# A change to a kernel

A Trainium2 kernel in raw Bass. Each change is traced through the code before it is run; then its result is given, and at the end why.

## The inputs

From the reference program:

~~~python
kernel_name = 'mk_cond_resid_d2_seqx_r4_488e15'
~~~

The reference program's inputs, by name, type and shape:

~~~text
x: float32 [4, 512, 256]
cond_1024: float32 [4, 256]
L0_cond_base_up: float32 [256, 256]
L0_cond_base_down: float32 [256, 256]
L0_cond_ln_gamma: float32 [256]
L0_cond_ln_beta: float32 [256]
L0_cond_W1: float32 [256, 256]
L0_cond_bias1: float32 [256]
L0_cond_W2: float32 [256, 8192]
L0_cond_bias2: float32 [8192]
L1_cond_Wx: float32 [256, 256]
L1_cond_Wh: float32 [256, 256]
L1_cond_b: float32 [256]
~~~

## The kernel

This version passes the check below. Parts that the changes do not touch are left out, as marked.

~~~python
from contextlib import ExitStack
import concourse.bass as bass
from concourse import mybir
F32 = mybir.dt.float32
BF16 = mybir.dt.bfloat16
ALU = mybir.AluOpType
ACT = mybir.ActivationFunctionType
AX = mybir.AxisListType
P = 128
RANK = 8
LN_EPS = 1e-5
TS = 16
PAIR = 2 * TS
NPART = 3
def adaptive_lowrank_then_recurrence(nc, x, cond, base_up, base_down, ln_gamma, ln_beta, W1, bias1, W2,
                                     bias2, Wx, Wh, b_rnn, out):
    B, T, D = x.shape
    K2 = D // P
    NTYPE = 4
    A1, B1, A2, B2 = range(NTYPE)
    Q = B * RANK
# ... lines 22 to 32 stand in the diff
    assert B * PAIR == P
    assert Q == 32 and K2 == 2 and D == 256 and T == 512 and NCH == 4
    with ExitStack() as ctx:
        def sb(name, shape, dt=F32):
            return ctx.enter_context(nc.sbuf_tensor(name, shape, dt))
        def sem(name):
            return ctx.enter_context(nc.semaphore(name))
        bank = [ctx.enter_context(nc.psum_tensor(f"bank{i}", [P, 512], F32)) for i in range(8)]
        cond_sb = sb("cond_sb", [B, D])
        gamma_sb = sb("gamma_sb", [B, D])
# ... lines 43 to 49 stand in the diff
        down_sb = sb("down_sb", [P, K2, D])
        wx_sb = sb("wx_sb", [P, K2, D])
        wh_sb = sb("wh_sb", [P, K2, D])
        b_rows = sb("b_rows", [NPART, D])
        zeros = sb("zeros", [P, P])
        ident = sb("ident", [P, P])
# ... lines 56 to 62 stand in the diff
        std = sb("std", [B, 1])
        rstd = sb("rstd", [B, 1])
        cn = sb("cn", [B, D])
        eps_sb = sb("eps_sb", [B, 1])
        cT = sb("cT", [P, K2, B])
# ... lines 68 to 79 stand in the diff
        xT = sb("xT", [P, K2, B, T])
        u_sb = sb("u_sb", [P, B, P])
        v_sb = sb("v_sb", [Q, 2, B, HQ])
        mid0 = sb("mid0", [P, K2, B, P])
        mid_fill = sb("mid_fill", [P, K2, P])
        x2T = sb("x2T", [P, K2, T * B])
        whp = [sb(f"whp{i}", [P, K2, D], BF16) for i in range(NPART)]
        wxp = [sb(f"wxp{i}", [P, K2, D], BF16) for i in range(NPART)]
        wres = sb("wres", [P, 2, K2, D])
        b_part = sb("b_part", [NPART, 2, D], BF16)
        b_res = sb("b_res", [NPART, 2, D])
        b3 = sb("b3", [NPART, NPART, D])
        b3h = sb("b3h", [P, D], BF16)
        xp = [sb(f"xp{i}", [P, K2, TC], BF16) for i in range(NPART)]
        x_res = sb("x_res", [P, K2, TC])
        h_ring = w2_sb[:, :, A2:].rearrange("p k j n -> p k (j n)")[:, :, 0:RING * W].rearrange(
# ... lines 96 to 99 left out
        y_sb = sb("y_sb", [P, K2, B, PAIR])
        o_sb = sb("o_sb", [P, D])
# ... lines 102 to 104 left out
        ld_cond = sem("ld_cond")
        ld_gb = sem("ld_gb")
        ld_w1 = sem("ld_w1")
        ld_bias2 = sem("ld_bias2")
# ... lines 109 to 119 stand in the diff
        std_ready = sem("std_ready")
        cn_ready = sem("cn_ready")
        condT_ready = sem("condT_ready")
        cT_psum = sem("cT_psum")
# ... lines 124 to 127 left out
        tr_ready = sem("tr_ready")
        tr_moved = sem("tr_moved")
        upT_psum = sem("upT_psum")
# ... lines 131 to 136 stand in the diff
        b1T_ready = sem("b1T_ready")
        u_psum = sem("u_psum")
        u_ready = sem("u_ready")
        v_psum = sem("v_psum")
        v_ready = sem("v_ready")
        mid_psum = sem("mid_psum")
        mid_ready = sem("mid_ready")
        up_psum = sem("up_psum")
        x2_first = sem("x2_first")
        x2_rest = sem("x2_rest")
        a2m_ready = sem("a2m_ready")
        b1m_ready = sem("b1m_ready")
        low_psum = sem("low_psum")
        low_moved = sem("low_moved")
        rows_psum = sem("rows_psum")
        rows_moved = sem("rows_moved")
        fmid_psum = sem("fmid_psum")
        fmid_ready = sem("fmid_ready")
        fup_psum = sem("fup_psum")
        x2_fill = sem("x2_fill")
# ... lines 157 to 168 left out
        y_ready = sem("y_ready")
        yT_ready = sem("yT_ready")
        o_ready = sem("o_ready")
# ... lines 172 to 199 stand in the diff
            for pair in range(NPAIR):
                body(pair, pair == 0, pair == NPAIR - 1)
        @block.sync
        def _(sp):
            w2v = W2.rearrange("(k p) (j n) -> k p j n", p=P, j=NTYPE)
            def load_x(n):
# ... lines 206 to 215 stand in the diff
            sp.dma_start(wx_sb[:], Wx.rearrange("(k p) n -> p k n", p=P)).then_inc(ld_rnn, 16)
            sp.dma_start(wh_sb[:], Wh.rearrange("(k p) n -> p k n", p=P)).then_inc(ld_rnn, 16)
            load_w2(1)
            for n in range(1, NTT):
                load_x(n)
            def write_pair(done_pair):
                sp.wait_ge(o_ready, done_pair + 1)
                for b in range(B):
                    sp.dma_start(out[b, bass.ds(done_pair * PAIR, PAIR), :],
                                 o_sb[PAIR * b:PAIR * (b + 1), :]).then_inc(out_done, 16)
            def output(pair, first, last):
                if not first:
                    write_pair(pair - 1)
                if last:
                    write_pair(pair)
            over_pairs(output)
            sp.wait_ge(out_done, 16 * B * NPAIR)
        @block.gpsimd
        def _(pool):
            nc.gpsimd.memset(zeros[:], 0.0).then_inc(pool_step, 1)
            nc.gpsimd.memset(ones[:], 1.0).then_inc(const_ready, 1)
            nc.gpsimd.memset(b3h[:], 0.0).then_inc(pool_step, 1)
            nc.gpsimd.memset(eps_sb[:], LN_EPS).then_inc(const_ready, 1)
            pool.wait_ge(pool_step, 2)
            nc.gpsimd.affine_select(out=ident[:], in_=zeros[:], compare_op=ALU.not_equal, fill=1.0, base=0,
                                    pattern=[[-1, P]], channel_multiplier=1).then_inc(const_ready, 1)
            nc.gpsimd.affine_select(out=sel3[:].rearrange("p q r -> p (q r)"), in_=zeros[:],
                                    compare_op=ALU.not_equal, fill=1.0, base=0,
# ... lines 244 to 251 stand in the diff
                ins.then_inc(pool_step, 1)
                pool.wait_ge(pool_step, count[0])
            def parts(src, dst):
                then_wait(nc.gpsimd.tensor_copy(dst[0][:], src[:]))
                then_wait(nc.gpsimd.tensor_tensor(wres[:, 0], src[:], dst[0][:], ALU.subtract))
                then_wait(nc.gpsimd.tensor_copy(dst[1][:], wres[:, 0]))
                then_wait(nc.gpsimd.tensor_tensor(wres[:, 1], wres[:, 0], dst[1][:], ALU.subtract))
                return nc.gpsimd.tensor_copy(dst[2][:], wres[:, 1])
# ... lines 260 to 267 left out
            row = ident[0:NPART, 0:NPART]
            then_wait(nc.gpsimd.tensor_scalar(b3[:, 0], b_part[:, 0], row[:, 0:1], None, ALU.mult))
            then_wait(nc.gpsimd.tensor_scalar(b3[:, 1], b_part[:, 1], row[:, 1:2], None, ALU.mult))
            then_wait(nc.gpsimd.tensor_scalar(b3[:, 2], b_res[:, 1], row[:, 2:3], None, ALU.mult))
            then_wait(nc.gpsimd.tensor_tensor(b3[:, 0], b3[:, 0], b3[:, 1], ALU.add))
            nc.gpsimd.tensor_tensor(b3h[0:NPART], b3[:, 0], b3[:, 2], ALU.add).then_inc(bp_ready, 1)
            pool.wait_ge(ld_rnn, 32)
# ... lines 275 to 294 stand in the diff
            for m in range(K2):
                nc.scalar.copy(h_start[:, m, 0:B], bank[7][:, B * m:B * (m + 1)]).then_inc(h_ready, 1)
            for k in range(K2):
                act.wait_ge(tr_ready, k + 1)
                nc.scalar.copy(xT[:, k, :, 0:P], bank[6 - k][:].rearrange("p (b t) -> p b t", b=B)).then_inc(
                    tr_moved, 1)
            act.wait_ge(hpre_ready, 1)
            act.wait_ge(ld_w1, 32)
            for m in range(K2):
                nc.scalar.activation(gT[:, m, :], bank[7][:, 32 + B * m:32 + B * (m + 1)], ACT.Gelu,
# ... lines 305 to 316 stand in the diff
                nc.scalar.copy(xp[0][:], x2T[:, :, bass.ds(col0, TC)]).then_inc(xp1_ready, 1)
            def x_part2(tile_no):
                act.wait_ge(xr_ready, tile_no + 1)
                nc.scalar.copy(xp[1][:], x_res[:]).then_inc(xp2_ready, 1)
            act.wait_ge(x2_first, K2)
            x_part1(0)
            x_part2(0)
            def move_rows(done_pair):
                act.wait_ge(yT_ready, K2 * (done_pair + 1))
# ... lines 326 to 337 stand in the diff
                for s in range(PAIR):
                    tile, i = 2 * pair + s // TS, s % TS
                    for m in range(K2):
                        act.wait_ge(z_ready, 2 * PAIR * pair + 2 * s + m + 1)
                        zt = zbank(s // TS, s % 2, m)[:, B * (s % TS // 2):B * (s % TS // 2 + 1)]
                        nc.scalar.activation(h_ring[:, m, slot(pair, s), 0:B], zt, ACT.Tanh).then_inc(h_ready, 1)
                    if not (last and s >= TS):
                        if i == 0:
                            if tile + 1 in REST:
                                act.wait_ge(x2_rest, REST[tile + 1])
                            if (tile + 1) % (P // TS) == 0:
                                act.wait_ge(x2_fill, B * K2 * ((tile + 1) // (P // TS)))
                            if tile > 2:
                                act.wait_ge(y_ready, tile - 2)
                            x_part1((PAIR * pair + TS * (s // TS + 1)) * B)
                        if i == 1:
# ... lines 354 to 362 stand in the diff
            over_pairs(states)
        @block.vector
        def _(dve):
            steps = [0]
            def then_wait(ins):
                steps[0] += 1
                ins.then_inc(dve_step, 1)
# ... lines 370 to 375 left out
            then_wait(nc.vector.tensor_scalar(cn[:], cond_sb[:], mv[:, 0:1], rstd[:], ALU.subtract, ALU.mult))
            dve.wait_ge(ld_gb, 32)
            then_wait(nc.vector.tensor_tensor(cn[:], cn[:], gamma_sb[:], ALU.mult))
            nc.vector.tensor_tensor(cn[:], cn[:], beta_sb[:], ALU.add).then_inc(cn_ready, 1)
            dve.wait_ge(const_ready, 4)
            nc.vector.tensor_reduce(rmask[:], sel3[:].rearrange("p q r -> p r q"), AX.X, ALU.add)
            then_wait(nc.vector.tensor_reduce(bmask[:], sel3[:].rearrange("p (j b) r -> p b j r", b=B), AX.XY,
                                              ALU.add))
            dve.wait_ge(cT_psum, 1)
            nc.vector.tensor_copy(cT[:].rearrange("p k b -> p (k b)"),
# ... lines 386 to 421 stand in the diff
            def x_res1(tile_no, col0):
                dve.wait_ge(xp1_ready, tile_no + 1)
                nc.vector.tensor_tensor(x_res[:], x2T[:, :, bass.ds(col0, TC)], xp[0][:],
                                        ALU.subtract).then_inc(xr_ready, 1)
            def x_part3(tile_no):
                dve.wait_ge(xp2_ready, tile_no + 1)
                nc.vector.tensor_tensor(xp[2][:], x_res[:], xp[1][:], ALU.subtract).then_inc(xp3_ready, 1)
            dve.wait_ge(x2_first, K2)
            x_res1(0, 0)
            x_part3(0)
            def output_sum(p, col0, in_pair):
                if p == 0 and not (isinstance(in_pair, int) and in_pair == 0):
                    dve.wait_ge(yT_ready, K2 * in_pair)
                for k in range(K2):
                    last = nc.vector.tensor_tensor(
                        y_sb[:, k, :, TS * p:TS * (p + 1)],
                        x2T[:, k, bass.ds(col0, TC)].rearrange("p (t b) -> p b t", b=B),
# ... lines 439 to 474 stand in the diff
                    q = s % 2
                    tile, i = 2 * pair + s // TS, s % TS
                    for k in range(K2):
                        dve.wait_ge(h_ready, 2 * PAIR * pair + 2 * s + k + 1)
# ... lines 479 to 481 left out
                    for k in range(K2):
                        dve.wait_ge(r_ready, 2 * PAIR * pair + 2 * s + k + 1)
                        nc.vector.tensor_tensor(l_ring[:, k, q, 0:B], r_ring[:, k, q, 0:B], r_hi[:, k, q, 0:B],
                                                ALU.subtract).then_inc(l_ready, 1)
                    if not (last and s >= TS):
                        if i == 1:
                            x_res1(tile + 1, (PAIR * pair + TS * (s // TS + 1)) * B)
                        if i == 2:
                            x_part3(tile + 1)
                    if s == SUMS and not first:
                        output_sum(1, (PAIR * pair - TS) * B, pair - 1)
                    if s == TS + SUMS:
# ... lines 494 to 505 stand in the diff
            over_pairs(residues)
        @block.tensor
        def _(pe):
            zeros_h = zeros[:].bitcast(BF16)
            pe.wait_ge(pool_step, 1)
            for _ in range(WARM):
                nc.tensor.matmul(bank[0][:, 0:D], zeros_h[:, 0:P], zeros_h[:, 0:D], start=True, stop=True)
            pe.wait_ge(const_ready, 4)
            pe.wait_ge(ld_cond, 16)
            for k in range(K2):
# ... lines 516 to 524 stand in the diff
                for b in range(B):
                    last = nc.tensor.transpose(bank[6 - k][:, P * b:P * (b + 1)], x_sb[:, b, 0, P * k:P * (k + 1)],
                                               ident[:])
                last.then_inc(tr_ready, 1)
            def base_down_product(m, k):
                pe.wait_ge(tr_moved, k + 1)
                nc.tensor.matmul(columns(bank[4 + m][:]), down_sb[:, k, P * m:P * (m + 1)], xT[:, k, :, 0:P],
                                 start=(k == 0), stop=False, skip_group_check=True)
# ... lines 533 to 570 stand in the diff
                last = nc.tensor.transpose(bank[7][:, 16 + B * k:16 + B * (k + 1)], cn[:, P * k:P * (k + 1)],
                                           ident[0:B, 0:B])
            last.then_inc(cT_psum, 1)
            pe.wait_ge(ld_down, 16)
            base_down_product(0, 0)
            pe.wait_ge(ld_w1, 32)
            pe.wait_ge(cT_ready, 1)
            for m in range(K2):
                for k in range(K2):
# ... lines 580 to 628 stand in the diff
                if halves[0] == 0 and pairs[0] == (0, 0):
                    nc.tensor.matmul(zb, b3h[:, P * m:P * (m + 1)], ones[:], start=True, stop=False,
                                     skip_group_check=True)
                for k in halves:
                    for w, v in pairs:
# ... lines 634 to 639 stand in the diff
                    if not (isinstance(done_pair, int) and done_pair == 0):
# ... lines 641 to 688 stand in the diff
                last.then_inc(rows_psum, 1)
            def recurrence(pair, first, last):
                for s in range(PAIR):
                    p, q = s // TS, s % 2
                    tile, i = 2 * pair + p, s % TS
                    col0 = B * (s % TS // 2)
                    done = 2 * PAIR * pair + 2 * s
                    def product(part, k, m, rhs, stop=False):
                        n = B if stop else W
                        return nc.tensor.matmul(zbank(p, q, m)[:, col0:col0 + n], whp[part][:, k, P * m:P * (m + 1)],
                                                rhs[:, 0:n],
                                                start=False, stop=stop, skip_group_check=True)
                    for k in range(K2):
                        pe.wait_ge(h_ready, done + k + 1)
# ... lines 703 to 705 left out
                    pe.wait_ge(r_ready, done + 1)
# ... lines 707 to 709 left out
                    pe.wait_ge(r_ready, done + 2)
                    for part in range(2):
                        product(part, 1, 0, r_hi[:, 1, q, :])
                    pe.wait_ge(l_ready, done + 1)
                    product(0, 0, 0, l_ring[:, 0, q, :])
                    pe.wait_ge(l_ready, done + 2)
                    product(0, 1, 0, l_ring[:, 1, q, :], stop=True).then_inc(z_ready, 1)
                    for part in range(2):
                        product(part, 1, 1, r_hi[:, 1, q, :])
                    product(0, 0, 1, l_ring[:, 0, q, :])
# ... lines 720 to 745 stand in the diff
            pe.wait_ge(wxp_ready, 1)
            pe.wait_ge(bp_ready, 1)
            for arrived, pairs in ((xp1_ready, PAIRS6[0:3]), (xp2_ready, PAIRS6[3:5]), (xp3_ready, PAIRS6[5:6])):
                pe.wait_ge(arrived, 1)
                for q in range(2):
                    for m in range(K2):
                        input_products(0, q, m, range(K2), pairs)
# ... lines 753 to 773 left out
~~~

## The check

Each version is built for the chip and then run in the instruction-level simulator with its race detector on. The run must end, and the outputs must be finite and agree with the reference within bounds. A version can fail by a data race, a semaphore race, a deadlock, NaN or inf, wrong values, a read of memory that it has not written, or a refusal by the build. The simulator fills memory that was never written with NaN and refuses most reads of bytes that still belong to an earlier tile.

## Change 1, to the kernel above

~~~diff
--- before.py
+++ after.py
@@ -22,11 +22,13 @@
     WCOL = D * RANK
     CH = 512
     NCH = WCOL // CH
+    NPC = NCH // 2
     NTT = T // P
     NTILE = T // TS
     NPAIR = NTILE // 2
     RING = 2 * PAIR
     TC = TS * B
+    DC = CH // RANK
     W = 52
     HQ = P // 2
     WARM = 16
@@ -43,7 +45,7 @@
         beta_sb = sb("beta_sb", [B, D])
         w1_sb = sb("w1_sb", [P, K2, D])
         bias1_sb = sb("bias1_sb", [P, K2])
-        bias2_sb = sb("bias2_sb", [NTYPE, WCOL])
+        bias2_sb = sb("bias2_sb", [2 * NTYPE, NPC, CH])
         w2_sb = sb("w2_sb", [P, K2, NTYPE, WCOL])
         x_sb = sb("x_sb", [P, B, NTT, D])
         up_sb = sb("up_sb", [P, K2, D])
@@ -56,7 +58,7 @@
         sel3 = sb("sel3", [P, P // RANK, RANK])
         rmask = sb("rmask", [P, RANK])
         bmask = sb("bmask", [P, B])
-        quadrant = sb("quadrant", [NTYPE, NTYPE, Q])
+        quadrant = sb("quadrant", [2 * NTYPE, 2 * NTYPE, Q])
         ones = sb("ones", [P, TC // 2], BF16)
         stats = sb("stats", [B, 6])
         mv = sb("mv", [B, 2])
@@ -68,12 +70,11 @@
         gT = sb("gT", [P, K2, B])
         gRep = sb("gRep", [P, K2, B, RANK])
         wmul = sb("wmul", [P, 2, CH])
-        fac = sb("fac", [P, D])
+        fac = [sb(f"fac{h}", [P, NPC, 2, DC]) for h in range(2)]
         a2T = sb("a2T", [P, K2, Q])
         b1T = sb("b1T", [P, K2, Q])
-        facm = sb("facm", [P, B, D])
-        b1m = sb("b1m", [Q, B, D])
-        b2s = sb("b2s", [P, D])
+        a2m = sb("a2m", [P, B, D])
+        b1m = sb("b1m", [P, B, D])
         upT = sb("upT", [P, K2, D])
         wd = sb("wd", [P, B, K2, D])
         wu = sb("wu", [P, B, K2, D])
@@ -109,11 +110,12 @@
         ld_x = [sem(f"ld_x{n}") for n in range(NTT)]
         ld_down = sem("ld_down")
         ld_up = sem("ld_up")
-        ld_w2 = [[[sem(f"ld_w2_{h}_{c}_{k}") for k in range(K2)] for c in range(NCH)] for h in range(2)]
+        ld_w2 = [[[sem(f"ld_w2_{h}_{c}_{k}") for k in range(K2)] for c in range(NPC)] for h in range(2)]
         ld_b = sem("ld_b")
         ld_rnn = sem("ld_rnn")
         const_ready = sem("const_ready")
         pool_step = sem("pool_step")
+        zeroed = sem("zeroed")
         dve_step = sem("dve_step")
         quadrant_ready = sem("quadrant_ready")
         var_ready = sem("var_ready")
@@ -131,6 +133,10 @@
         upT_ready = sem("upT_ready")
         w_ready = [sem(f"w_ready{h}") for h in range(2)]
         fac_ready = [sem(f"fac_ready{h}") for h in range(2)]
+        a2_ready = sem("a2_ready")
+        b2_ready = sem("b2_ready")
+        a1_ready = sem("a1_ready")
+        b1_ready = sem("b1_ready")
         a2T_psum = sem("a2T_psum")
         a2T_ready = sem("a2T_ready")
         b1T_psum = sem("b1T_psum")
@@ -172,28 +178,42 @@
         out_done = sem("out_done")
         block = ctx.enter_context(nc.Block())
         HALVES = ((A2, B2), (A1, B1))
+        ROWS0, ROWS1 = slice(0, Q), slice(2 * Q, 3 * Q)
+        ODD0, ODD1 = slice(Q, 2 * Q), slice(3 * Q, 4 * Q)
+        def factor(h, rows):
+            return fac[h][rows].rearrange("p c e n -> p (c e n)")
         def slot(pair, s):
             return (PAIR * pair + s) % RING
         def state_before(pair, s, k):
             return h_start[:, k] if pair == 0 and s == 0 else h_ring[:, k, slot(pair, s - 1)]
         def state_hi_before(pair, s, k):
             return h_start_hi[:, k] if pair == 0 and s == 0 else h_hi[:, k, slot(pair, s - 1)]
-        SUMS, TURN, ROWS, PREFETCH = 3, 4, 5, 8
-        LOW, UNIT, ROWS_STEP = 1, 3, 12
+        SUMS, TURN, ROWS = 3, 4, 5
+        FILL, NJ, TURN_ROWS = 10, 5, 12
+        FIRST_J = 2
         NUNIT = B * (NTT - 1)
-        REST = {2: 2, 4: 5, 6: 6}
-        def unit_of(tile):
-            return 1 + (tile - UNIT) // B, (tile - UNIT) % B
-        def is_unit(tile):
-            return UNIT <= tile < UNIT + NUNIT
+        NMAKE = B * 8
+        NFILL = NMAKE + 4 * (NUNIT - B)
+        MOVE = (4, 5, 8, 9, 10)
+        REST = {2: 2, 4: 4, 6: 6}
+        INPUTS = (11, 11, 0, 11, 10, 9)
+        LOW_DOWN, LOW_UP, MID, UP = range(4)
+        def job(tile, j):
+            n = NJ * tile + j - FIRST_J
+            if not 0 <= n < NFILL:
+                return None
+            if n < NMAKE:
+                b, w = n // 8, n % 8
+                return (LOW_DOWN, LOW_UP, MID, UP)[w // 2], b, w % 2
+            return (MID, UP)[(n - NMAKE) % 4 // 2], B + (n - NMAKE) // 4, (n - NMAKE) % 2
+        def unit_of(u):
+            return 1 + u // B, u % B
+        def last_unit(u):
+            return B * K2 * (u // B + 1)
         def zbank(p, q, m):
             return bank[4 * p + 2 * q + m]
-        def low_out(tile, s):
-            return bank[4 * (1 - tile % 2) + 1 + s % 3][:, P:P + D]
-        def fmid_out(tile, m):
-            return bank[4 * (1 - tile % 2) + 1 + m][:, P:2 * P]
-        def fup_out(tile, n):
-            return bank[4 * (1 - tile % 2) + 3 - 2 * n][:, P:2 * P]
+        def job_out(tile, j):
+            return bank[4 * (1 - tile % 2) + 1 + j % 3][:, P:P + D]
         def rows_out(tile):
             return bank[4 * (1 - tile % 2) + 3][:, 2 * P:4 * P]
         def over_pairs(body):
@@ -206,10 +226,11 @@
                 sp.dma_start(x_sb[:, :, n], x[:, P * n:P * (n + 1)].rearrange("b p d -> p b d")).then_inc(ld_x[n], 16)
             def load_w2(h):
                 j = min(HALVES[h])
-                for c in range(NCH):
+                for c in range(NPC):
                     for k in range(K2):
-                        sp.dma_start(w2_sb[:, k, j:j + 2, CH * c:CH * (c + 1)],
-                                     w2v[k, :, j:j + 2, CH * c:CH * (c + 1)]).then_inc(ld_w2[h][c][k], 16)
+                        sp.dma_start(w2_sb[:, k, j:j + 2, 2 * CH * c:2 * CH * (c + 1)],
+                                     w2v[k, :, j:j + 2, 2 * CH * c:2 * CH * (c + 1)]).then_inc(ld_w2[h][c][k], 16)
+            sp.dma_start(w1_sb[:], W1.rearrange("(k p) n -> p k n", p=P)).then_inc(ld_w1, 16)
             load_x(0)
             sp.dma_start(down_sb[:], base_down.rearrange("(k p) n -> p k n", p=P)).then_inc(ld_down, 16)
             load_w2(0)
@@ -244,8 +265,12 @@
                                     pattern=[[-RANK, P // RANK], [-1, RANK]],
                                     channel_multiplier=1).then_inc(const_ready, 1)
             pool.wait_ge(const_ready, 4)
-            nc.gpsimd.tensor_copy(quadrant[:], ident[0:NTYPE, 0:NTYPE].unsqueeze(2).broadcast_to(
-                [NTYPE, NTYPE, Q])).then_inc(quadrant_ready, 1)
+            nc.gpsimd.tensor_copy(quadrant[:], ident[0:2 * NTYPE, 0:2 * NTYPE].unsqueeze(2).broadcast_to(
+                [2 * NTYPE, 2 * NTYPE, Q])).then_inc(quadrant_ready, 1)
+            for h in range(2):
+                nc.gpsimd.memset(fac[h][:], 0.0).then_inc(zeroed, 1)
+            nc.gpsimd.memset(a2m[:], 0.0).then_inc(zeroed, 1)
+            nc.gpsimd.memset(b1m[:], 0.0).then_inc(zeroed, 1)
             count = [2]
             def then_wait(ins):
                 count[0] += 1
@@ -275,20 +300,24 @@
             parts(wx_sb, wxp).then_inc(wxp_ready, 1)
             pool.wait_ge(wxp_ready, 1)
             parts(wh_sb, whp).then_inc(whp_ready, 1)
-            pool.wait_ge(w_ready[0], NCH)
+            pool.wait_ge(w_ready[0], NPC)
             nc.gpsimd.memset(h_ring[:, :, :, B:W], 0.0).then_inc(pad_ready, 1)
         @block.scalar
         def _(act):
             act.dma_start(cond_sb[:], cond).then_inc(ld_cond, 16)
-            act.dma_start(bias2_sb[:], bias2.rearrange("(j n) -> j n", j=NTYPE)).then_inc(ld_bias2, 16)
-            act.dma_start(w1_sb[:], W1.rearrange("(k p) n -> p k n", p=P)).then_inc(ld_w1, 16)
             act.dma_start(gamma_sb[:], ln_gamma.partition_broadcast(B)).then_inc(ld_gb, 16)
             act.dma_start(beta_sb[:], ln_beta.partition_broadcast(B)).then_inc(ld_gb, 16)
             act.dma_start(bias1_sb[:], bias1.rearrange("(k p) -> p k", p=P),
                           allow_slow_non_contiguous=True).then_inc(ld_w1, 16)
+            for h in range(2):
+                for t in range(2):
+                    j = min(HALVES[h]) + t
+                    act.dma_start(bias2_sb[NTYPE * h + 2 * t:NTYPE * h + 2 * (t + 1)],
+                                  bias2.rearrange("(j c e n) -> j e c n", j=NTYPE, e=2, n=CH)[j]).then_inc(ld_bias2, 16)
             act.wait_ge(const_ready, 4)
             act.wait_ge(var_ready, 1)
             nc.scalar.activation(std[:], mv[:, 1:2], ACT.Sqrt, bias=eps_sb[:]).then_inc(std_ready, 1)
+            nc.scalar.preload_act_table(ACT.Gelu)
             act.dma_start(up_sb[:], base_up.rearrange("(k p) n -> p k n", p=P)).then_inc(ld_up, 16)
             act.dma_start(b_rows[:], b_rnn.partition_broadcast(NPART)).then_inc(ld_b, 16)
             act.wait_ge(condT_ready, 1)
@@ -305,12 +334,19 @@
                                      bias=bias1_sb[:, m:m + 1]).then_inc(g_ready, 1)
             act.wait_ge(upT_psum, 1)
             nc.scalar.copy(upT[:].rearrange("p k n -> p (k n)"), bank[6][:]).then_inc(upT_ready, 1)
+            act.wait_ge(fac_ready[0], NPC)
+            act.wait_ge(zeroed, 4)
+            nc.scalar.copy(fac[0][ROWS1, :, 1], fac[0][ODD1, :, 0]).then_inc(b2_ready, 1)
             act.wait_ge(a2T_psum, 1)
             nc.scalar.copy(a2T[:].rearrange("p k q -> p (k q)"), bank[7][:, 64:64 + K2 * Q]).then_inc(a2T_ready, 1)
+            for b in range(B):
+                nc.scalar.mul(a2m[ROWS1, b], factor(0, ROWS0), bmask[ROWS0, b:b + 1]).then_inc(a2m_ready, 1)
             for m in range(K2):
                 act.wait_ge(mid_psum, m + 1)
                 nc.scalar.activation(mid0[:, m].rearrange("p b t -> p (b t)"), bank[4 + m][:], ACT.Gelu).then_inc(
                     mid_ready, 1)
+            act.wait_ge(fac_ready[1], NPC)
+            nc.scalar.copy(fac[1][ROWS0, :, 1], fac[1][ODD0, :, 0]).then_inc(a1_ready, 1)
             act.wait_ge(b1T_psum, 1)
             nc.scalar.copy(b1T[:].rearrange("p k q -> p (k q)"), bank[7][:, 128:128 + K2 * Q]).then_inc(b1T_ready, 1)
             def x_part1(col0):
@@ -326,12 +362,14 @@
                 if not (isinstance(done_pair, int) and done_pair == 0):
                     act.wait_ge(out_done, 16 * B * done_pair)
                 nc.scalar.copy(o_sb[:], zbank(1, 0, 0)[:, D:2 * D]).then_inc(o_ready, 1)
-            def fill_mid(tile, m):
-                act.wait_ge(fmid_psum, K2 * (tile - UNIT) + m + 1)
-                nc.scalar.activation(mid_fill[:, m], fmid_out(tile, m), ACT.Gelu).then_inc(fmid_ready, 1)
+            def mask_b1(b):
+                nc.scalar.mul(b1m[ROWS0, b], factor(1, ROWS1), bmask[ROWS1, b:b + 1]).then_inc(b1m_ready, 1)
+            def fill_mid(tile, j, u, m):
+                act.wait_ge(fmid_psum, K2 * u + m + 1)
+                nc.scalar.activation(mid_fill[:, m], job_out(tile, j)[:, 0:P], ACT.Gelu).then_inc(fmid_ready, 1)
             def fill_rows(tile):
-                n, b = unit_of(tile + 1)
-                act.wait_ge(rows_psum, tile + 1 - UNIT + 1)
+                n, b = unit_of(tile)
+                act.wait_ge(rows_psum, tile + 1)
                 nc.scalar.copy(xT[:, :, b, P * n:P * (n + 1)],
                                rows_out(tile).rearrange("p (k t) -> p k t", k=K2)).then_inc(rows_moved, 1)
             def states(pair, first, last):
@@ -354,9 +392,11 @@
                             x_part2(tile + 1)
                     if s == ROWS and not first:
                         move_rows(pair - 1)
-                    if is_unit(tile) and i in (2, 3):
-                        fill_mid(tile, i - 2)
-                    if is_unit(tile + 1) and i == ROWS_STEP:
+                    if tile == 0 and 2 <= i < 2 + B:
+                        mask_b1(i - 2)
+                    if i < FILL and i % 2 == 1 and (made := job(tile, i // 2)) and made[0] == MID:
+                        fill_mid(tile, i // 2, made[1], made[2])
+                    if tile < NUNIT and i == TURN_ROWS:
                         fill_rows(tile)
                 if last:
                     move_rows(pair)
@@ -386,36 +426,36 @@
                                   bank[7][:, 16:16 + K2 * B]).then_inc(cT_ready, 1)
             dve.wait_ge(g_ready, 2)
             nc.vector.tensor_copy(gRep[:], gT[:].unsqueeze(3).broadcast_to([P, K2, B, RANK])).then_inc(grep_ready, 1)
-            DC = CH // RANK
             def keep_rank(h, c):
-                rows = slice(Q * min(HALVES[h]), Q * min(HALVES[h]) + 2 * Q)
                 dve.wait_ge(w_ready[h], c + 1)
-                tmp = wmul[rows, c % 2].rearrange("p (d r) -> p d r", r=RANK)
+                tmp = wmul[:, c].rearrange("p (d r) -> p d r", r=RANK)
                 then_wait(nc.vector.tensor_tensor(
-                    tmp, bank[c][rows, :].rearrange("p (d r) -> p d r", r=RANK),
-                    rmask[rows].unsqueeze(1).broadcast_to([2 * Q, DC, RANK]), ALU.mult))
-                nc.vector.tensor_reduce(fac[rows, DC * c:DC * (c + 1)], tmp, AX.X, ALU.add).then_inc(fac_ready[h], 1)
+                    tmp, bank[NPC * h + c][:].rearrange("p (d r) -> p d r", r=RANK),
+                    rmask[:].unsqueeze(1).broadcast_to([P, DC, RANK]), ALU.mult))
+                nc.vector.tensor_reduce(fac[h][:, c, 0], tmp, AX.X, ALU.add).then_inc(fac_ready[h], 1)
                 dve.wait_ge(fac_ready[h], c + 1)
-            for c in range(NCH):
+            dve.wait_ge(zeroed, 4)
+            for c in range(NPC):
                 keep_rank(0, c)
-            keep_rank(1, 0)
+            nc.vector.tensor_copy(fac[0][ROWS0, :, 1], fac[0][ODD0, :, 0]).then_inc(a2_ready, 1)
             dve.wait_ge(u_psum, 1)
-            rows = slice(Q * B2, Q * (B2 + 1))
-            nc.vector.tensor_tensor(u_sb[rows], bank[6][rows, :].rearrange("p (b t) -> p b t", b=B),
-                                    bmask[rows].unsqueeze(2).broadcast_to([Q, B, P]), ALU.mult).then_inc(u_ready, 1)
-            for c in range(1, NCH):
+            nc.vector.tensor_tensor(u_sb[ROWS1], bank[6][ROWS1, :].rearrange("p (b t) -> p b t", b=B),
+                                    bmask[ROWS1].unsqueeze(2).broadcast_to([Q, B, P]), ALU.mult).then_inc(u_ready, 1)
+            for c in range(NPC):
                 keep_rank(1, c)
+            nc.vector.tensor_copy(fac[1][ROWS1, :, 1], fac[1][ODD1, :, 0]).then_inc(b1_ready, 1)
             def mask_v(h):
                 dve.wait_ge(v_psum, h + 1)
                 nc.vector.tensor_tensor(v_sb[:, h],
-                                        bank[6][0:Q, B * HQ * h:B * HQ * (h + 1)].rearrange("p (b t) -> p b t", b=B),
+                                        bank[6 + h][0:Q, 0:B * HQ].rearrange("p (b t) -> p b t", b=B),
                                         bmask[0:Q].unsqueeze(2).broadcast_to([Q, B, HQ]), ALU.mult).then_inc(
                                             v_ready, 1)
             def make_x2(n, t0, t1):
                 return nc.vector.scalar_tensor_tensor(
                     out=x2T[:, n].rearrange("p (t b) -> p b t", b=B)[:, :, t0:t1], in0=xT[:, n, :, t0:t1], scalar=2.0,
                     in1=bank[4 + n][:].rearrange("p (b t) -> p b t", b=B)[:, :, t0:t1], op0=ALU.mult, op1=ALU.add)
-            mask_v(0)
+            for h in range(2):
+                mask_v(h)
             for n in range(K2):
                 dve.wait_ge(up_psum, n + 1)
                 make_x2(n, 0, PAIR).then_inc(x2_first, 1)
@@ -439,36 +479,20 @@
                         h_ring[:, k, slot(in_pair, TS * p):slot(in_pair, TS * p) + TS, 0:B].rearrange("p t b -> p b t"), ALU.add)
                 last.then_inc(y_ready, 1)
             def rest_of_first_quarter(i):
-                if i in (0, 3):
-                    make_x2(i // 3, PAIR, 2 * PAIR).then_inc(x2_rest, 1)
-                if i == 4:
-                    mask_v(1)
-                if 5 <= i < 9:
-                    n, quarter = (i - 5) // 2, 2 + (i - 5) % 2
+                if i in (0, 3, 4, 5, 6, 7):
+                    n, quarter = ((1, 1), (0, 1), (1, 2), (1, 3), (0, 2), (0, 3))[max(0, i - 2)]
                     dve.wait_ge(up_psum, K2 + n + 1)
                     make_x2(n, PAIR * quarter, PAIR * (quarter + 1)).then_inc(x2_rest, 1)
-                if i == 11:
-                    nc.vector.tensor_copy(b2s[Q * A2:Q * (A2 + 1)], fac[Q * B2:Q * (B2 + 1)]).then_inc(a2m_ready, 1)
-                if i >= 12:
-                    b = i - 12
-                    nc.vector.tensor_scalar(facm[Q * A2:Q * (A2 + 1), b], fac[Q * A2:Q * (A2 + 1)],
-                                            bmask[Q * A2:Q * (A2 + 1), b:b + 1], None, ALU.mult).then_inc(a2m_ready, 1)
-            def move_low(which, i):
-                j = i - 3
-                dve.wait_ge(low_psum, B * K2 * which + j + 1)
-                b, k = j // K2, j % K2
-                dst, base = (wd, down_sb) if which == 0 else (wu, upT)
-                nc.vector.tensor_tensor(dst[:, b, k], low_out(LOW + which, j), base[:, k], ALU.add).then_inc(
-                    low_moved, 1)
-            def mask_b1(b):
-                nc.vector.tensor_scalar(b1m[:, b], fac[Q * B1:Q * (B1 + 1)], bmask[Q * B1:Q * (B1 + 1), b:b + 1],
-                                        None, ALU.mult).then_inc(b1m_ready, 1)
-            def fill_x2(tile, n):
-                t, b = unit_of(tile)
-                dve.wait_ge(fup_psum, K2 * (tile - UNIT) + n + 1)
+            def move_low(tile, j, which, b, k):
+                dve.wait_ge(low_psum, 4 * b + 2 * (which - LOW_DOWN) + k + 1)
+                dst, base = (wd, down_sb) if which == LOW_DOWN else (wu, upT)
+                nc.vector.tensor_tensor(dst[:, b, k], job_out(tile, j), base[:, k], ALU.add).then_inc(low_moved, 1)
+            def fill_x2(tile, j, u, n):
+                t, b = unit_of(u)
+                dve.wait_ge(fup_psum, K2 * u + n + 1)
                 nc.vector.scalar_tensor_tensor(
                     out=x2T[:, n].rearrange("p (t b) -> p b t", b=B)[:, b, P * t:P * (t + 1)],
-                    in0=xT[:, n, b, P * t:P * (t + 1)], scalar=2.0, in1=fup_out(tile, n), op0=ALU.mult,
+                    in0=xT[:, n, b, P * t:P * (t + 1)], scalar=2.0, in1=job_out(tile, j)[:, 0:P], op0=ALU.mult,
                     op1=ALU.add).then_inc(x2_fill, 1)
             def residues(pair, first, last):
                 for s in range(PAIR):
@@ -494,12 +518,11 @@
                         output_sum(0, PAIR * pair * B, pair)
                     if tile == 0:
                         rest_of_first_quarter(i)
-                    if tile in (LOW, LOW + 1) and 3 <= i < 11:
-                        move_low(tile - LOW, i)
-                    if tile == LOW and 11 <= i < 15:
-                        mask_b1(i - 11)
-                    if is_unit(tile) and i in (6, 8):
-                        fill_x2(tile, (i - 6) // 2)
+                    if i in MOVE and (made := job(tile, MOVE.index(i))):
+                        if made[0] in (LOW_DOWN, LOW_UP):
+                            move_low(tile, MOVE.index(i), *made)
+                        if made[0] == UP:
+                            fill_x2(tile, MOVE.index(i), made[1], made[2])
                 if last:
                     dve.wait_ge(h_ready, 2 * PAIR * (pair + 1) + 2)
                     output_sum(1, (PAIR * pair + TS) * B, pair)
@@ -516,9 +539,9 @@
                 last = nc.tensor.transpose(bank[7][:, B * k:B * (k + 1)], cond_sb[:, P * k:P * (k + 1)],
                                            ident[0:B, 0:B])
             last.then_inc(condT_ready, 1)
-            def bias_product(c):
-                nc.tensor.matmul(bank[c][:], quadrant[:].rearrange("j i q -> j (i q)"),
-                                 bias2_sb[:, CH * c:CH * (c + 1)], start=True, stop=False, skip_group_check=True)
+            def bias_product(h, c):
+                nc.tensor.matmul(bank[NPC * h + c][:], quadrant[:, NTYPE * h:NTYPE * (h + 1)].rearrange("j i q -> j (i q)"),
+                                 bias2_sb[:, c], start=True, stop=False, skip_group_check=True)
             def columns(ps, b=B):
                 return ps.rearrange("p (b t) -> p b t", b=b)
             def first_transposes(k):
@@ -533,38 +556,37 @@
             def w_products(h, c):
                 for k in range(K2):
                     pe.wait_ge(ld_w2[h][c][k], 16)
-                    for j in HALVES[h]:
-                        last = nc.tensor.matmul(bank[c][Q * j:Q * (j + 1), :],
+                    for g in range(NTYPE):
+                        j, e = HALVES[h][0] + g // 2, 2 * c + g % 2
+                        last = nc.tensor.matmul(bank[NPC * h + c][Q * g:Q * (g + 1), :],
                                                 gRep[:, k].rearrange("p b r -> p (b r)"),
-                                                w2_sb[:, k, j, CH * c:CH * (c + 1)], start=False,
+                                                w2_sb[:, k, j, CH * e:CH * (e + 1)], start=False,
                                                 stop=(k == K2 - 1), skip_group_check=True)
                 last.then_inc(w_ready[h], 1)
-            def factor_transposes(j, h, col0, done):
+            def factor_transposes(h, rows, col0, done):
                 for k in range(K2):
-                    pe.wait_ge(fac_ready[h], NCH // K2 * (k + 1))
                     last = nc.tensor.transpose(bank[7][:, col0 + Q * k:col0 + Q * (k + 1)],
-                                               fac[Q * j:Q * (j + 1), P * k:P * (k + 1)],
-                                               ident[Q * j:Q * (j + 1), Q * j:Q * (j + 1)])
+                                               factor(h, rows)[:, P * k:P * (k + 1)], ident[rows, rows])
                 last.then_inc(done, 1)
             def base_up_product(n, k):
                 nc.tensor.matmul(bank[4 + n][:], upT[:, k, P * n:P * (n + 1)],
                                  mid0[:, k].rearrange("p b t -> p (b t)"), start=(k == 0), stop=False,
                                  skip_group_check=True)
             def v_product(h, k):
-                last = nc.tensor.matmul(columns(bank[6][0:Q, B * HQ * h:B * HQ * (h + 1)]), b1T[:, k],
+                last = nc.tensor.matmul(columns(bank[6 + h][0:Q, 0:B * HQ]), b1T[:, k],
                                         mid0[:, k, :, HQ * h:HQ * (h + 1)], start=(k == 0), stop=(k == K2 - 1))
                 if k == K2 - 1:
                     last.then_inc(v_psum, 1)
             def a1_product(h, n):
                 pe.wait_ge(v_ready, h + 1)
-                nc.tensor.matmul(columns(bank[4 + n][:])[:, :, HQ * h:HQ * (h + 1)], fac[Q * A1:Q * (A1 + 1), P * n:P * (n + 1)],
+                nc.tensor.matmul(columns(bank[4 + n][:])[:, :, HQ * h:HQ * (h + 1)], factor(1, ROWS0)[:, P * n:P * (n + 1)],
                                  v_sb[:, h], start=False, stop=(h == 1), skip_group_check=True).then_inc(up_psum, 1)
             pe.wait_ge(ld_x[0], 16)
             first_transposes(0)
             first_transposes(1)
-            pe.wait_ge(ld_bias2, 16)
+            pe.wait_ge(ld_bias2, 16 * NTYPE)
             pe.wait_ge(quadrant_ready, 1)
-            bias_product(0)
+            bias_product(0, 0)
             pe.wait_ge(cn_ready, 1)
             pe.wait_ge(h_ready, 2)
             for k in range(K2):
@@ -580,49 +602,52 @@
                     last = nc.tensor.matmul(bank[7][:, 32 + B * m:32 + B * (m + 1)], w1_sb[:, k, P * m:P * (m + 1)],
                                             cT[:, k, :], start=(k == 0), stop=(k == K2 - 1))
             last.then_inc(hpre_ready, 1)
-            bias_product(1)
             base_down_product(0, 1)
-            bias_product(2)
+            bias_product(0, 1)
             pe.wait_ge(grep_ready, 1)
             w_products(0, 0)
-            base_down_product(1, 0)
-            w_products(0, 1)
-            bias_product(3)
-            base_down_product(1, 1)
-            w_products(0, 2)
+            for k in range(K2):
+                base_down_product(1, k)
             pe.wait_ge(ld_up, 16)
             for i in range(K2 * K2):
                 last = nc.tensor.transpose(bank[6][:, P * i:P * (i + 1)],
                                            up_sb[:, i % K2, P * (i // K2):P * (i // K2 + 1)], ident[:])
             last.then_inc(upT_psum, 1)
-            w_products(0, 3)
-            w_products(1, 0)
-            factor_transposes(A2, 0, 64, a2T_psum)
+            w_products(0, 1)
+            bias_product(1, 0)
+            bias_product(1, 1)
+            pe.wait_ge(a2_ready, 1)
+            factor_transposes(0, ROWS0, 64, a2T_psum)
             pe.wait_ge(upT_ready, 1)
             pe.wait_ge(a2T_ready, 1)
             for k in range(K2):
-                last = nc.tensor.matmul(columns(bank[6][Q * B2:Q * (B2 + 1), :]), a2T[:, k], xT[:, k, :, 0:P],
+                last = nc.tensor.matmul(columns(bank[6][ROWS1, :]), a2T[:, k], xT[:, k, :, 0:P],
                                         start=(k == 0), stop=(k == K2 - 1))
             last.then_inc(u_psum, 1)
-            w_products(1, 1)
+            pe.wait_ge(b2_ready, 1)
             pe.wait_ge(u_ready, 1)
             for m in range(K2):
-                nc.tensor.matmul(columns(bank[4 + m][:]), fac[Q * B2:Q * (B2 + 1), P * m:P * (m + 1)],
-                                 u_sb[Q * B2:Q * (B2 + 1)], start=False, stop=True, skip_group_check=True).then_inc(
-                                     mid_psum, 1)
-            w_products(1, 2)
+                nc.tensor.matmul(columns(bank[4 + m][:]), factor(0, ROWS1)[:, P * m:P * (m + 1)], u_sb[ROWS1],
+                                 start=False, stop=True, skip_group_check=True).then_inc(mid_psum, 1)
+            w_products(1, 0)
             pe.wait_ge(mid_ready, K2)
             for k in range(K2):
                 base_up_product(0, k)
-            w_products(1, 3)
+            w_products(1, 1)
             for k in range(K2):
                 base_up_product(1, k)
-            factor_transposes(B1, 1, 128, b1T_psum)
+            pe.wait_ge(b1_ready, 1)
+            factor_transposes(1, ROWS1, 128, b1T_psum)
             pe.wait_ge(b1T_ready, 1)
-            for k in range(K2):
-                v_product(0, k)
-            for n in range(K2):
-                a1_product(0, n)
+            for h in range(2):
+                for k in range(K2):
+                    v_product(h, k)
+            pe.wait_ge(a1_ready, 1)
+            for h in range(2):
+                for n in range(K2):
+                    if h == 1:
+                        pe.wait_ge(x2_first, n + 1)
+                    a1_product(h, n)
             PAIRS6 = [(0, 0), (1, 0), (2, 0), (0, 1), (1, 1), (0, 2)]
             def input_products(p, q, m, halves, pairs=PAIRS6):
                 zb = zbank(p, q, m)[:, 0:TC // 2]
@@ -634,6 +659,17 @@
                         rhs = xp[v][:, k].rearrange("p (t q b) -> p t q b", q=2, b=B)[:, :, q, :]
                         nc.tensor.matmul(zb, wxp[w][:, k, P * m:P * (m + 1)], rhs, start=False, stop=False,
                                          skip_group_check=True)
+            def input_product(p, n):
+                q, m, i = n // 26, n // 13 % K2, n % 13
+                zb = zbank(p, q, m)[:, 0:TC // 2]
+                if i == 0:
+                    nc.tensor.matmul(zb, b3h[:, P * m:P * (m + 1)], ones[:], start=True, stop=False,
+                                     skip_group_check=True)
+                else:
+                    k, (w, v) = (i - 1) // 6, PAIRS6[(i - 1) % 6]
+                    rhs = xp[v][:, k].rearrange("p (t q b) -> p t q b", q=2, b=B)[:, :, q, :]
+                    nc.tensor.matmul(zb, wxp[w][:, k, P * m:P * (m + 1)], rhs, start=False, stop=False,
+                                     skip_group_check=True)
             def output_transpose(done_pair, n):
                 if n == 0:
                     pe.wait_ge(y_ready, 2 * done_pair + 2)
@@ -641,48 +677,41 @@
                         pe.wait_ge(o_ready, done_pair)
                 nc.tensor.transpose(zbank(1, 0, 0)[:, D + P * n:D + P * (n + 1)],
                                     y_sb[:, n].rearrange("p b t -> p (b t)"), ident[:]).then_inc(yT_ready, 1)
-            def rest_of_first_quarter(i):
-                if i in (0, 1):
-                    v_product(1, i)
-                if i in (4, 5):
-                    a1_product(1, i - 4)
-            def low_product(which, i):
-                b, k = i // K2, i % K2
-                if which == 0:
-                    pe.wait_ge(a2m_ready, b + 2)
-                    left, right = facm[Q * A2:Q * (A2 + 1), b], b2s[Q * A2:Q * (A2 + 1), :]
+            def low_product(tile, j, e, which, b, k):
+                if which == LOW_DOWN:
+                    pe.wait_ge(a2m_ready, b + 1)
+                    left, right = a2m, fac[0]
                 else:
                     pe.wait_ge(b1m_ready, b + 1)
-                    left, right = b1m[:, b], fac[Q * A1:Q * (A1 + 1), :]
-                if i >= 3:
-                    pe.wait_ge(low_moved, B * K2 * which + i - 2)
-                nc.tensor.matmul(low_out(LOW + which, i), left[:, P * k:P * (k + 1)], right, start=True,
-                                 stop=True).then_inc(low_psum, 1)
-            def unit_product(tile, i):
-                t, b = unit_of(tile)
-                u, n, k = tile - UNIT, i // 2 % K2, i % K2
-                if i == 0:
+                    left, right = b1m, fac[1]
+                ins = nc.tensor.matmul(job_out(tile, j)[:, P * e:P * (e + 1)], left[:, b, P * k:P * (k + 1)],
+                                       right[:, e].rearrange("p e n -> p (e n)"), start=True, stop=True)
+                if e == 1:
+                    ins.then_inc(low_psum, 1)
+            def mid_product(tile, j, k, u, m):
+                t, b = unit_of(u)
+                if k == 0 and m == 0:
                     pe.wait_ge(rows_moved, u + 1)
-                if i == 2 and u > 0:
-                    pe.wait_ge(x2_fill, K2 * u)
-                if i == 4:
+                    if u < B:
+                        pe.wait_ge(low_moved, 4 * (b + 1))
+                    else:
+                        pe.wait_ge(x2_fill, K2 * (u - 1))
+                ins = nc.tensor.matmul(job_out(tile, j)[:, 0:P], wd[:, b, k, P * m:P * (m + 1)],
+                                       xT[:, k, b, P * t:P * (t + 1)], start=(k == 0), stop=(k == K2 - 1))
+                if k == K2 - 1:
+                    ins.then_inc(fmid_psum, 1)
+            def up_product(tile, j, k, u, n):
+                b = unit_of(u)[1]
+                if k == 0 and n == 0:
                     pe.wait_ge(fmid_ready, K2 * (u + 1))
-                if i < 4:
-                    ins = nc.tensor.matmul(fmid_out(tile, n), wd[:, b, k, P * n:P * (n + 1)],
-                                           xT[:, k, b, P * t:P * (t + 1)], start=(k == 0), stop=(k == K2 - 1))
-                    if k == K2 - 1:
-                        ins.then_inc(fmid_psum, 1)
-                else:
-                    ins = nc.tensor.matmul(fup_out(tile, n), wu[:, b, k, P * n:P * (n + 1)], mid_fill[:, k],
-                                           start=(k == 0), stop=(k == K2 - 1))
-                    if k == K2 - 1:
-                        ins.then_inc(fup_psum, 1)
+                ins = nc.tensor.matmul(job_out(tile, j)[:, 0:P], wu[:, b, k, P * n:P * (n + 1)], mid_fill[:, k],
+                                       start=(k == 0), stop=(k == K2 - 1))
+                if k == K2 - 1:
+                    ins.then_inc(fup_psum, 1)
             def turn_rows(tile):
-                n, b = unit_of(tile + 1)
+                n, b = unit_of(tile)
                 if b == 0:
                     pe.wait_ge(ld_x[n], 16)
-                if tile + 1 == UNIT:
-                    pe.wait_ge(low_moved, 2 * B * K2)
                 for k in range(K2):
                     last = nc.tensor.transpose(rows_out(tile)[:, P * k:P * (k + 1)], x_sb[:, b, n, P * k:P * (k + 1)],
                                                ident[:])
@@ -720,26 +749,25 @@
                     product(0, 1, 1, l_ring[:, 1, q, :], stop=True).then_inc(z_ready, 1)
                     if TURN <= s < TURN + K2 and not first:
                         output_transpose(pair - 1, s - TURN)
-                    if tile == 0:
-                        rest_of_first_quarter(i)
-                    if tile in (LOW, LOW + 1) and i < PREFETCH:
-                        low_product(tile - LOW, i)
-                    if is_unit(tile) and i < PREFETCH:
-                        unit_product(tile, i)
-                    if is_unit(tile + 1) and i == ROWS_STEP:
+                    if i < FILL and (made := job(tile, i // 2)):
+                        if made[0] in (LOW_DOWN, LOW_UP):
+                            low_product(tile, i // 2, i % 2, *made)
+                        if made[0] == MID:
+                            mid_product(tile, i // 2, i % 2, made[1], made[2])
+                        if made[0] == UP:
+                            up_product(tile, i // 2, i % 2, made[1], made[2])
+                    if tile < NUNIT and i == TURN_ROWS:
                         turn_rows(tile)
-                    if i >= PREFETCH and not (last and p == 1):
-                        if i == PREFETCH:
+                    if i >= FILL and not (last and p == 1):
+                        if i == FILL:
                             pe.wait_ge(xp3_ready, tile + 2)
                             if p == 0 and not first:
                                 pe.wait_ge(o_ready, pair)
                             if tile == 0:
-                                pe.wait_ge(x2_rest, 4)
-                        e = i - PREFETCH
-                        if i < ROWS_STEP or i > ROWS_STEP + 1:
-                            input_products(1 - p, e // 4, e // 2 % 2, [e % 2])
-                        if i == ROWS_STEP + 1:
-                            input_products(1 - p, 1, 0, range(K2))
+                                pe.wait_ge(x2_rest, 6)
+                        e = i - FILL
+                        for n in range(sum(INPUTS[:e]), sum(INPUTS[:e + 1])):
+                            input_product(1 - p, n)
                 if last:
                     for n in range(K2):
                         output_transpose(pair, n)
~~~

### Trace

1. Hunks in order.
- Constants: NPC=2 and DC=64.
- Buffers: `bias2_sb` becomes [8,2,512] and `quadrant` [8,8,32]. `fac` becomes two [128,2,2,64] tiles, `a2m`/`b1m` become [128,4,256], and `b2s` goes.
- Semaphores: `ld_w2` is regrouped; `zeroed`, `a2_ready`, `b2_ready`, `a1_ready` and `b1_ready` are added.
- Schedule: `job(tile, j)`, `MOVE`, `INPUTS`, `FILL`=10, `REST`, and `job_out` in banks 1..3 or 5..7, columns 128:384.
- sync: W1 moves to this queue, and W2 loads come in double chunks.
- gpsimd: four memsets raise `zeroed`; the `w_ready[0]` wait becomes 2.
- scalar: four bias2 loads, a table preload, odd-row copies, `a2m`/`b1m` masks, new `fill_mid` and `fill_rows`.
- vector: `keep_rank` on 128 rows, both `mask_v` early, six `make_x2`, new `move_low` and `fill_x2`.
- tensor: bias/W products in banks 0..3, `v_product` in banks 6 and 7, then the job loop and `input_product`.

2. Layout. For h=0, bias rows 0..3 are A2 e0, A2 e1, B2 e0, B2 e1. `j, e = HALVES[h][0] + g // 2, 2 * c + g % 2` gives the same groups, and "(j c e n)" makes chunk 2c+e. Row 4h+g is chosen by `quadrant[:, NTYPE * h:NTYPE * (h + 1)]`. ROWS0 then holds slot 0 for even chunks, and the copy from ODD0 fills slot 1 for odd ones, so "p (c e n)" is in D order. The layout is consistent. SBUF per partition: bias2 -4096 bytes, `quadrant` +512, `fac` +1024, `b2s` -1024. It shrinks.

3. Can a 128-row `low_product` read unwritten rows? `a2m` is zeroed, then only ROWS1 is filled; `fac[0]` is zeroed, then slot 0 is written everywhere. The scalar engine's `act.wait_ge(zeroed, 4)` and the vector engine's own wait order those writes. Products outside rows 64:96 are finite values times zero. `b1m` with `fac[1]` is alike on rows 0:32. The mask inputs are ordered: scalar waits `a2T_psum`, which PE raises after `a2_ready`; `b1T_psum` likewise follows `b1_ready`.

4. Is bank 7 free for `v_product(1, k)`, which writes rows 0:32, columns 0:256? PE has already waited for `h_ready` 2, `cT_ready`, `grep_ready` (after `g_ready` 2), `a2T_ready` and `b1T_ready`, which cover every reader of that bank. Before `a1_product(1, n)` the line `pe.wait_ge(x2_first, n + 1)` keeps PE off bank 4+n until DVE has read its first quarter.

5. `REST[4]` is 4, yet tile 4 needs quarter 2 of both halves, and (0,2) is the fifth increment. Is the read early? PE executes `pe.wait_ge(x2_rest, 6)` in tile 0 at i=10, and scalar reaches tile 3 only through later `z_ready` values. That chain orders it.

6. Banks in tile 0. Job j=2 uses bank 7, j=3 bank 5, j=4 bank 6. Bank 5 still feeds `make_x2` at DVE i=4 and 5. PE writes it at i=6, after `l_ready` of step 6, which DVE raises later than those reads in its queue; the Trainium skill (PSUM page) calls the VectorE queue strict FIFO. Inputs sum to 52: bank 4 for n 0..12, bank 5 for 13..25, bank 6 for 26..38, bank 7 for 39..51. Bank 5 starts at i=11, after the DVE read at i=9. Bank 7 starts at i=14, after `fill_rows` at i=12 via the step 13 `h_ready`.

7. Job order by hand, n = 5*tile + j - 2. Tile 0: j=2 → n=0 (LOW_DOWN k0), j=3 → n=1 (LOW_DOWN k1), j=4 → n=2 (LOW_UP k0). Tile 1: j=0 → n=3 (LOW_UP k1), j=1 → n=4 (MID, u=0, m=0). PE runs job j at i=2j and 2j+1. DVE moves job j at i=`MOVE[j]`, with `MOVE = (4, 5, 8, 9, 10)`.

8. Can PE get past the first MID job? At tile 1, i=2 (s=18), `mid_product` has k=0, m=0, u=0. `rows_moved` 1 comes from tile 0, i=12. Next is `pe.wait_ge(low_moved, 4 * (b + 1))`, that is 4. The moves of n=0,1,2 at DVE tile 0, i=8,9,10 give 3. The fourth is n=3, job j=0 of tile 1, and `MOVE.index(4)` is 0, so DVE does it at tile 1, i=4, s=20.

9. Can DVE reach s=20 while PE is held inside s=18? DVE starts it with `dve.wait_ge(h_ready, 2 * PAIR * pair + 2 * s + k + 1)`, 41 then 42. `h_ready` begins at 2 from `h_start` and gains 2 per step's Tanh. PE has issued the z products of steps 0..18 before the job, so scalar can bring it to 2 + 38 = 40. Values 41 and 42 need `z_ready` of step 19, which PE has not issued. DVE therefore finishes s=19 (needs 39, 40) and stops. PE waits on DVE, DVE on scalar, scalar on PE. `low_moved` has no other increment in the printed lines.

10. Does that hold for other units? PE at job j waiting on job j-1 needs `MOVE[j-1]` ≤ 2j+1. Unit 1: n=12, tile 2, j=4, 9 ≤ 9. Unit 2: n=20, tile 4, j=2, 5 ≤ 5. Unit 3: n=28, tile 6, j=0, and the move was in the preceding tile. Unit 0 has j=1, 4 ≤ 3, false. Later units wait `x2_fill` K2*(u-1), a unit further back. UP jobs wait for `fill_mid` at i=2j-1, which is reachable. Only the first unit fails.

11. Weighing. Layout, zero fill and bank order close on printed waits. The cycle at tile 1, i=2 uses static Python indices in pair 0 and does not depend on timing. The forecast is a deadlock: PE on `low_moved` 4, DVE on `h_ready` 41, scalar on the step 19 `z_ready`.

Verdict before the run: it deadlocks (chance of passing: 4 in 100).

### Result

The version deadlocked.

~~~text
DeadlockException: Deadlock detected!
simulate(): machine quiescent with 64 timeline(s) still parked — deadlock:
  core 0 I-24528: parked on SemWait { wait: SyncWait { sync_type: semaphore, id: 96, ant_name: Some("barrier_Pool_Activation_PE_DVE_SP_gather"), wait_mode: sem_ge_imm, wait_value: Some(4), wait_reg: None }, receive_overhead_ns: 8 }
  core 0 I-2809: parked on SemWait { wait: SyncWait { sync_type: semaphore, id: 177, ant_name: Some("h_ready"), wait_mode: sem_ge_imm, wait_value: Some(41), wait_reg: None }, receive_overhead_ns: 7 }
  core 0 I-351: parked on SemWait { wait: SyncWait { sync_type: semaphore, id: 180, ant_name: Some("z_ready"), wait_mode: sem_ge_imm, wait_value: Some(39), wait_reg: None }, receive_overhead_ns: 8 }
[cut]
~~~

## Trying a fix

Steps 8 and 9 found this cycle. The vector engine's `h_ready` 41 is its wait at s=20, and the scalar engine's `z_ready` 39 belongs to step 19. `MOVE[0]` being 4 sets it off; the move must come by i=3.

~~~diff
--- before.py
+++ after.py
@@ -195,5 +195,5 @@
         NMAKE = B * 8
         NFILL = NMAKE + 4 * (NUNIT - B)
-        MOVE = (4, 5, 8, 9, 10)
+        MOVE = (3, 5, 8, 9, 10)
         REST = {2: 2, 4: 4, 6: 6}
         INPUTS = (11, 11, 0, 11, 10, 9)
~~~

The vector engine reaches s=19 with `h_ready` 40, and job 0 was issued by i=1, so `low_moved` reaches 4 while PE waits at i=2. The other moves stay put. Job 0's bank is read before job 3 reuses it at i=6, and earlier `fill_x2` writes touch columns not yet read. Tile 0 has no job 0. The main risk is a fault in later tiles that the deadlock hid. Chance of passing: 90 in 100.

The patched version passed the check.

The run confirms that moving the result of job 0 at i=3 removes the cycle, and the check found no second fault in later tiles; the patched version was not run on a chip. The patch cures the fault and adds no wait. Where job 0 has a move on the vector engine, that move comes one step earlier, and PE still issues the job at i=0 and i=1. "the move must come by i=3" holds only while `mid_product` waits for all four moves: it reads `wd`, not `wu`, so its wait is another place to mend the cycle. It could count only the `wd` moves, up to `4 * b + 2`, if `up_product`, which reads `wu`, then waited for `4 * (b + 1)`.

## Why change 1 failed

The rule comes from the code: a wait must not need an increment that lies behind the waiter's own later work. Before the change, `turn_rows` waited for `2 * B * K2` at i=12 of tile 2, after every `move_low` (i=3..10 of tiles 1 and 2). A chip would hang as well; the Trainium skill's page on debugging hangs names unsatisfiable semaphore waits as a cause.

The trace in hindsight. Steps 8, 9 and 10 decided it, and they hold. With `MOVE[0]` at 3, step 10's test for unit 0 becomes 3 ≤ 3, while units 1 and 2 keep 9 ≤ 9 and 5 ≤ 5. The patched version, which keeps the layout, zero fill, bank order and `REST`, supports steps 2 to 6 in the simulator only.

To carry over. When work is re-timed into slots of an in-order loop, set for each wait the step at which it is issued against the step of the increment it needs, the first use above all. Also ask whether the consumer needs all that the wait counts: here `mid_product` needed `wd` but not `wu`. A count taken off one wait must still be covered by a wait that PE passes before the consumer that needs it, here `up_product`.
